# Bilinear interaction of 120 field pairs with per-pair weight and bias

A Trainium2 kernel in raw Bass, and a series of changes to it. Each change is traced through the code, then its result is given.

The batch is processed in two blocks of 1024 rows, and each block walks 64 groups of one or two field pairs in four steps of two 128-row tiles. The sync engine loads fields, weights and biases. The vector engine fetches the next field row into `unturned`, PE transposes it into a free PSUM slot, and the scalar and vector engines split it, like the weights, into a high and a low float32r part. PE accumulates three high/low products per chunk into `slots`, the vector engine multiplies by the partner field into `staged`, GPSIMD adds the bias and the scalar engine stores the result. Semaphores order the hand-overs, most of them with counts computed from the group number `g.seq`, the row number and the step `s`; `slot_drained` opens at 4 so that the first group finds its slots free.

## The reference

~~~python
import numpy as np
import jax
import jax.numpy as jnp
def _softmax(x, axis=-1):
    return jax.nn.softmax(x, axis=axis)
def _gelu(x):
    return jax.nn.gelu(x, approximate=True)
def _silu(x):
    return jax.nn.silu(x)
def _sigmoid(x):
    return jax.nn.sigmoid(x)
def _layernorm(x, axis=-1, eps=1e-05):
    m = jnp.mean(x, axis=axis, keepdims=True)
    v = jnp.var(x, axis=axis, keepdims=True)
    return (x - m) / jnp.sqrt(v + eps)
def _scatter_add(tgt, idx, src, axis=0):
    return tgt.at[idx].add(src)
def _segment_sum(src, seg, n):
    return jax.ops.segment_sum(src, seg, n)
kernel_name = 'mk_rec_standalone_d1_rec_r8_7e6605'
def setup_inputs(seed: int=0):
    np.random.seed(seed)
    _w = jnp.asarray
    def _rec_inputs():
        import jax
        import jax.numpy as jnp
        _rk = jax.random.key(seed)
        r_emb_inputs = 7.22013e-05 + 1.00017 * jax.random.normal(jax.random.fold_in(_rk, 1), (2048, 16, 256), jnp.float32)
        return r_emb_inputs
    r_emb_inputs = _rec_inputs()
    def _L0_rec_setup():
        import jax, jax.numpy as jnp
        import numpy as np
        NUM_FIELDS = 16
        EMBED = 256
        BATCH = 256
        NUM_PAIRS = NUM_FIELDS * (NUM_FIELDS - 1) // 2
        key = jax.random.key(seed)
        k1, k2, k3 = jax.random.split(key, 3)
        emb_inputs = jax.random.normal(k1, (BATCH, NUM_FIELDS, EMBED), dtype=jnp.float32)
        bound = 1.0 / np.sqrt(NUM_PAIRS)
        weight = jax.random.uniform(k2, (NUM_PAIRS, EMBED, EMBED), dtype=jnp.float32, minval=-bound, maxval=bound)
        bias = jax.random.uniform(k3, (NUM_PAIRS, EMBED), dtype=jnp.float32, minval=-bound, maxval=bound)
        return {'emb_inputs': emb_inputs, 'weight': weight, 'bias': bias}
    _L0_rec_all = _L0_rec_setup()
    _L0_rec_in = {k: v for k, v in _L0_rec_all.items() if k in ('weight', 'bias')}
    del _L0_rec_all
    return {'r_emb_inputs': r_emb_inputs, 'L0_rec_weight': _L0_rec_in['weight'], 'L0_rec_bias': _L0_rec_in['bias']}
def reference(r_emb_inputs, L0_rec_weight, L0_rec_bias):
    import jax
    import jax.numpy as jnp
    def _L0_rec_ref(emb_inputs, weight, bias):
        import jax, jax.numpy as jnp
        import numpy as np
        NUM_FIELDS = 16
        EMBED = 256
        BATCH = 256
        NUM_PAIRS = NUM_FIELDS * (NUM_FIELDS - 1) // 2
        row_idx, col_idx = np.triu_indices(NUM_FIELDS, k=1)
        p = emb_inputs[:, row_idx]
        q = emb_inputs[:, col_idx]
        out = jnp.einsum('bpe,pef->bpf', p, weight) * q + bias
        return out
    y = _L0_rec_ref(r_emb_inputs, L0_rec_weight, L0_rec_bias)
    return y
_drawn_inputs = setup_inputs
def setup_inputs(seed=0):
    import zlib
    import numpy as np
    out = dict(_drawn_inputs(seed))
    spreads = {}
    factors = {}
    for name, (base, spread) in spreads.items():
        noise = np.random.default_rng([zlib.crc32(name.encode()), seed]).standard_normal(out[name].shape)
        drawn = base * np.exp(spread * noise) if base else spread * noise
        out[name] = jnp.asarray(drawn.astype(out[name].dtype))
    for name, factor in factors.items():
        out[name] = (out[name] * factor).astype(out[name].dtype)
    return out
~~~

## The kernel

This version passes the check below.

~~~python
from contextlib import ExitStack, contextmanager
from typing import NamedTuple
import concourse.bass as bass
from concourse import mybir
F32 = mybir.dt.float32
F32R = mybir.dt.float32r
ALU = mybir.AluOpType
P = 128
FIELDS = 16
EMBED = 256
BATCH = 2048
PAIRS = FIELDS * (FIELDS - 1) // 2
BLOCKS = 2
TILES = BATCH // P // BLOCKS
STEP_TILES = 2
STEPS = TILES // STEP_TILES
CHUNKS = EMBED // P
HI, LO = 0, 1
ROWS = FIELDS - 1
EVEN_GROUPS = (FIELDS - 2) // 2
LAST_K = EVEN_GROUPS
BLOCK_GROUPS = (LAST_K + 1) ** 2
class Group(NamedTuple):
    seq: object
    before: object
    pair: object
    j: object
    width: int
    parity: int
    row: object
    next_i: object
    first: bool
    last: bool
class Walk:
    def __init__(self, eng):
        self.eng = eng
        self.seq = eng.alloc_register("groups_so_far")
        self.before = eng.alloc_register("group_before")
        self.pair = eng.alloc_register("pairs_so_far")
        eng.reg_mov(self.seq, 0)
        eng.reg_mov(self.before, 0)
    def bounded(self, value, high):
        return self.eng.bass.s_assert_within(value, 0, high, skip_runtime_bounds_check_because="the loops' ranges bound it")
    def start_block(self):
        self.eng.reg_mov(self.pair, 0)
    def one(self, group, blk, k, i, g, width, first=False, last=False):
        seq = self.eng.snap(self.bounded(self.eng.snap(self.seq), BLOCKS * BLOCK_GROUPS - 1))
        pair = self.eng.snap(self.bounded(self.eng.snap(self.pair), PAIRS - width))
        j = FIELDS - 1 if width == 1 else self.bounded(2 * k + i + 1 + 2 * g, FIELDS - width)
        before = self.eng.snap(self.before)
        group(Group(seq, before, pair, j, width, i, ROWS * blk + 2 * k + i, 2 * k + i + 1, first, last))
        self.eng.reg_mov(self.before, self.seq)
        self.eng.reg_add(self.seq, self.seq, 1)
        self.eng.reg_add(self.pair, self.pair, width)
    def row_pair(self, blk, k, group):
        if isinstance(k, int) and k == LAST_K:
            self.one(group, blk, k, 0, None, 1, last=True)
            return
        for i in range(2):
            self.one(group, blk, k, i, 0, 2, first=True)
            if not (isinstance(k, int) and k == LAST_K - 1):
                with self.eng.Fori(1, EVEN_GROUPS - k) as g:
                    self.one(group, blk, k, i, g, 2)
            if i == 0:
                self.one(group, blk, k, i, None, 1)
    def block(self, blk, group):
        with self.eng.Fori(0, LAST_K - 1) as k:
            self.row_pair(blk, k, group)
        self.row_pair(blk, LAST_K - 1, group)
        self.row_pair(blk, LAST_K, group)
def interaction_kernel(nc: bass.Bass, x: bass.AP, weight: bass.AP, bias: bass.AP, out: bass.AP):
    assert x.shape == (BATCH, FIELDS, EMBED) and weight.shape == (PAIRS, EMBED, EMBED)
    assert bias.shape == (PAIRS, EMBED) and out.shape == (BATCH, PAIRS, EMBED)
    with ExitStack() as ctx:
        def sbuf(name, shape, dtype):
            return ctx.enter_context(nc.sbuf_tensor(name, shape, dtype))
        def sem(name):
            return ctx.enter_context(nc.semaphore(name))
        rows = sbuf("rows", [P, TILES, FIELDS * EMBED], F32)
        turned = sbuf("turned", [P, 2, TILES, 2, CHUNKS, P], F32R)
        unturned = sbuf("unturned", [P, 2, STEP_TILES, EMBED], F32)
        w_raw = sbuf("w_raw", [P, 2, CHUNKS, EMBED], F32)
        w_split = sbuf("w_split", [P, 2, 2, 2, CHUNKS, EMBED], F32R)
        bias_all = sbuf("bias_all", [P, 2, 2 * EMBED], F32)
        staged = sbuf("staged", [P, STEPS, STEP_TILES, 2 * EMBED], F32)
        identity = sbuf("identity", [P, P], F32)
        slots = ctx.enter_context(nc.psum_tensor("slots", [P, STEPS, STEP_TILES, 2 * EMBED], F32))
        identity_zero = sem("identity_zero")
        identity_ready = sem("identity_ready")
        x_landed = sem("x_landed")
        w_landed = sem("w_landed")
        bias_landed = sem("bias_landed")
        w_hi_ready = sem("w_hi_ready")
        w_lo_ready = sem("w_lo_ready")
        unturned_ready = sem("unturned_ready")
        turned_psum = sem("turned_psum")
        turned_hi = sem("turned_hi")
        turned_lo = sem("turned_lo")
        matmul_done = sem("matmul_done")
        slot_drained = sem("slot_drained")
        bias_added = sem("bias_added")
        stored = [sem(f"stored_{s}") for s in range(STEPS)]
        x_cols = x.rearrange("(t p) n f -> p t (n f)", p=P)
        out_cols = out.rearrange("(t p) n f -> p t (n f)", p=P)
        w_rows = weight.rearrange("n (p c) f -> p n (c f)", c=CHUNKS)
        def step_tiles(s):
            return slice(STEP_TILES * s, STEP_TILES * (s + 1))
        def turning_slot(s):
            return (s + 2) % STEPS
        block = ctx.enter_context(nc.Block())
        @block.sync
        def _(sp):
            def load_fields(blk, m):
                if not (isinstance(m, int) and blk == 0 and m == 0):
                    sp.wait_ge(x_landed, 16 * (FIELDS // 2 * blk + m))
                sp.dma_start(rows[:, :, bass.ds(2 * EMBED * m, 2 * EMBED)],
                             x_cols[:, blk * TILES:(blk + 1) * TILES, bass.ds(2 * EMBED * m, 2 * EMBED)]
                             ).then_inc(x_landed, 16)
            earlier_bias_loads = sp.alloc_register("earlier_bias_loads")
            def load_group(g, start=False):
                sp.reg_mov(earlier_bias_loads, 16 * g.seq)
                if not start:
                    sp.wait_ge(w_lo_ready, g.seq)
                sp.dma_start(w_raw[:, 0:g.width].rearrange("p n c f -> p n (c f)"),
                             w_rows[:, bass.ds(g.pair, g.width), :]).then_inc(w_landed, 16)
                if start:
                    load_fields(0, 0)
                else:
                    sp.wait_ge(bias_added, STEPS * g.before)
                    sp.wait_ge(bias_landed, earlier_bias_loads)
                sp.dma_start(bias_all[:, bass.ds(g.seq % 2, 1), 0:g.width * EMBED],
                             bias[bass.ds(g.pair, g.width), :].rearrange("n f -> (n f)")
                             .unsqueeze(0).partition_broadcast(P)
                             ).then_inc(bias_landed, 16)
            def first_row_group(g):
                start = g.parity == 0 and g.first
                load_group(g, start)
                if g.parity == 0 and g.width == 2:
                    load_fields(0, 1 if start else walk.bounded((g.j + 1) // 2, FIELDS // 2 - 1))
            def row_pair_of_block_0(k):
                def load(g):
                    load_group(g)
                    if g.parity == 1 and g.first:
                        sp.wait_ge(slot_drained, STEPS * g.before)
                        load_fields(1, k - 1)
                walk.row_pair(0, k, load)
            def next_block_group(g):
                load_group(g)
                if g.parity == 0 and g.first:
                    sp.wait_ge(slot_drained, STEPS + STEPS * BLOCK_GROUPS)
                    load_fields(1, LAST_K - 1)
                    load_fields(1, LAST_K)
            walk = Walk(sp)
            walk.start_block()
            walk.row_pair(0, 0, first_row_group)
            with sp.Fori(1, LAST_K - 1) as k:
                row_pair_of_block_0(k)
            row_pair_of_block_0(LAST_K - 1)
            walk.row_pair(0, LAST_K, load_group)
            walk.start_block()
            walk.row_pair(1, 0, next_block_group)
            with sp.Fori(1, LAST_K - 1) as k:
                walk.row_pair(1, k, load_group)
            walk.row_pair(1, LAST_K - 1, load_group)
            walk.row_pair(1, LAST_K, load_group)
        @block.tensor
        def _(pe):
            def turn(row, s, parity):
                pe.wait_ge(unturned_ready, STEPS * row + s + 1)
                for t in range(STEP_TILES):
                    for c in range(CHUNKS):
                        at = P * (CHUNKS * t + c)
                        mm = pe.transpose(slots[:, turning_slot(s), 0, at:at + P],
                                          unturned[:, s % 2, t, c::CHUNKS], identity[:, :])
                mm.then_inc(turned_psum, 1)
            def group(g):
                cols = g.width * EMBED
                pe.wait_ge(w_hi_ready, g.seq + 1)
                pe.wait_ge(w_lo_ready, g.seq + 1)
                weights = w_split[:, bass.ds(g.seq % 2, 1)]
                for s in range(STEPS):
                    pe.wait_ge(slot_drained, STEPS * g.seq + s + 1)
                    turnings = STEPS * (g.row if g.first or g.last else g.row + 1)
                    turnings = turnings + turning_slot(s) + 1 if s < 2 else None
                    if g.first and s >= 2:
                        turnings = STEPS * (g.row + 1) + s - 1
                    if turnings is not None:
                        pe.wait_ge(turned_hi, turnings)
                        pe.wait_ge(turned_lo, turnings)
                    for t in range(STEP_TILES):
                        sums = slots[:, s, t, 0:cols]
                        for c in range(CHUNKS):
                            for part, parts in ((HI, (HI, LO)), (LO, (HI,))):
                                p = turned[:, g.parity, STEP_TILES * s + t, part, c, :]
                                for w in parts:
                                    mm = pe.matmul(sums, p,
                                                   weights[:, :, w, 0:g.width, c, :].rearrange("p o n f -> p (o n) f"),
                                                   start=(c == 0 and part == HI and w == HI),
                                                   stop=(c == CHUNKS - 1 and part == LO))
                    mm.then_inc(matmul_done, 1)
                    if g.first:
                        pe.wait_ge(slot_drained, STEPS * g.seq + s + 3)
                        turn(g.row + 1, s, 1 - g.parity)
            pe.wait_ge(identity_ready, 1)
            walk = Walk(pe)
            with pe.Fori(0, BLOCKS) as blk:
                walk.start_block()
                pe.wait_ge(slot_drained, STEPS + STEPS * BLOCK_GROUPS * blk)
                for s in range(STEPS):
                    turn(ROWS * blk, s, 0)
                walk.block(blk, group)
        @block.scalar
        def _(act):
            def split_turned(row, s, parity):
                act.wait_ge(turned_psum, STEPS * row + s + 1)
                nc.scalar.copy(turned[:, parity, step_tiles(s), HI].rearrange("p t c b -> p t (c b)"),
                               slots[:, turning_slot(s), 0, :].rearrange("p (t e) -> p t e", t=STEP_TILES)
                               ).then_inc(turned_hi, 1)
            def split_weights(seq, done):
                act.wait_ge(w_landed, 16 * (seq + 1))
                act.wait_ge(matmul_done, done)
                nc.scalar.copy(w_split[:, bass.ds(seq % 2, 1), HI].rearrange("p o n c f -> p (o n c f)"),
                               w_raw[:].rearrange("p n c f -> p (n c f)")).then_inc(w_hi_ready, 1)
            def store(blk, g, s):
                act.wait_ge(bias_added, STEPS * g.seq + s + 1)
                act.dma_start(out_cols[:, bass.ds(blk * TILES + STEP_TILES * s, STEP_TILES),
                                       bass.ds(g.pair * EMBED, g.width * EMBED)],
                              staged[:, s, :, 0:g.width * EMBED]).then_inc(stored[s], 16)
            walk = Walk(act)
            with act.Fori(0, BLOCKS) as blk:
                walk.start_block()
                def group(g):
                    if g.first:
                        split_turned(g.row + 1, 0, 1 - g.parity)
                    if not g.last:
                        split_weights(g.seq + 1, STEPS * g.seq)
                    for s in range(STEPS):
                        if g.first and s < STEPS - 1:
                            split_turned(g.row + 1, s + 1, 1 - g.parity)
                        store(blk, g, s)
                for s in range(STEPS):
                    split_turned(ROWS * blk, s, 0)
                split_weights(BLOCK_GROUPS * blk, STEPS * BLOCK_GROUPS * blk)
                walk.block(blk, group)
            for s in range(STEPS):
                act.wait_ge(stored[s], 16 * BLOCKS * BLOCK_GROUPS)
        @block.vector
        def _(dve):
            def fetch(i, s):
                nc.vector.tensor_copy(unturned[:, s % 2], rows[:, step_tiles(s), bass.ds(i * EMBED, EMBED)]
                                      ).then_inc(unturned_ready, 1)
            def split_turned(row, s, parity):
                dve.wait_ge(turned_hi, STEPS * row + s + 1)
                high = turned[:, parity, step_tiles(s), HI].rearrange("p t c b -> p t (c b)")
                nc.vector.tensor_tensor(turned[:, parity, step_tiles(s), LO].rearrange("p t c b -> p t (c b)"),
                                        slots[:, turning_slot(s), 0, :].rearrange("p (t e) -> p t e", t=STEP_TILES),
                                        high.bitcast(F32), ALU.subtract).then_inc(turned_lo, 1)
            def split_weights(seq):
                dve.wait_ge(w_hi_ready, seq + 1)
                half = w_split[:, bass.ds(seq % 2, 1)]
                nc.vector.tensor_tensor(half[:, :, LO].rearrange("p o n c f -> p (o n c f)"),
                                        w_raw[:].rearrange("p n c f -> p (n c f)"),
                                        half[:, :, HI].rearrange("p o n c f -> p (o n c f)").bitcast(F32),
                                        ALU.subtract).then_inc(w_lo_ready, 1)
            nc.vector.memset(staged[:, 0, 0, 0:2], 0.0).then_inc(slot_drained, STEPS)
            walk = Walk(dve)
            with dve.Fori(0, BLOCKS) as blk:
                walk.start_block()
                def group(g):
                    cols = g.width * EMBED
                    if g.first:
                        fetch(g.next_i, 0)
                        fetch(g.next_i, 1)
                    dve.wait_ge(x_landed, 16 * (FIELDS // 2 * blk + (g.j + g.width - 1) // 2 + 1))
                    for s in range(STEPS):
                        dve.wait_ge(matmul_done, STEPS * g.seq + s + 1)
                        dve.wait_ge(stored[s], 16 * g.seq)
                        nc.vector.tensor_tensor(staged[:, s, :, 0:cols], slots[:, s, :, 0:cols],
                                                rows[:, step_tiles(s), bass.ds(g.j * EMBED, cols)],
                                                ALU.mult).then_inc(slot_drained, 1)
                        if g.first and s >= 1:
                            split_turned(g.row + 1, s - 1, 1 - g.parity)
                            if s + 1 < STEPS:
                                fetch(g.next_i, s + 1)
                        if s == 1 and not g.last:
                            split_weights(g.seq + 1)
                    if g.first:
                        split_turned(g.row + 1, STEPS - 1, 1 - g.parity)
                dve.wait_ge(x_landed, 16 * (FIELDS // 2 * blk + 1))
                fetch(0, 0)
                fetch(0, 1)
                for s in range(STEPS):
                    split_turned(ROWS * blk, s, 0)
                    if s + 2 < STEPS:
                        fetch(0, s + 2)
                split_weights(BLOCK_GROUPS * blk)
                walk.block(blk, group)
        @block.gpsimd
        def _(pool):
            nc.gpsimd.memset(identity[:], 0.0).then_inc(identity_zero, 1)
            pool.wait_ge(identity_zero, 1)
            nc.gpsimd.affine_select(out=identity[:], in_=identity[:], compare_op=ALU.not_equal, fill=1.0,
                                    base=0, pattern=[[-1, P]], channel_multiplier=1).then_inc(identity_ready, 1)
            products = [pool.alloc_register(f"products_{n}") for n in range(2)]
            pool.reg_mov(products[0], STEPS + 1)
            def group(g):
                cols = g.width * EMBED
                biases = bias_all[:, bass.ds(g.seq % 2, 1), 0:cols].to_broadcast([P, STEP_TILES, cols])
                pool.wait_ge(bias_landed, 16 * (g.seq + 1))
                for s in range(STEPS):
                    pool.wait_ge(slot_drained, products[s % 2])
                    pool.reg_add(products[(s + 1) % 2], products[s % 2], 1)
                    nc.gpsimd.tensor_tensor(staged[:, s, :, 0:cols], staged[:, s, :, 0:cols], biases,
                                            ALU.add).then_inc(bias_added, 1)
            walk = Walk(pool)
            with pool.Fori(0, BLOCKS) as blk:
                walk.start_block()
                walk.block(blk, group)
def kernel(r_emb_inputs, L0_rec_weight, L0_rec_bias):
    import numpy as np
    import concourse.bacc as bacc
    from concourse.bass_utils import run_bass_kernel_spmd
    nc = bacc.Bacc("TRN2", target_bir_lowering=False, num_devices=1)
    arrays, aps = {}, []
    for name, a in (("x", r_emb_inputs), ("weight", L0_rec_weight), ("bias", L0_rec_bias)):
        a = np.ascontiguousarray(a)
        arrays[name] = a
        aps.append(nc.dram_tensor(name, a.shape, F32, kind="ExternalInput").ap())
    out = nc.dram_tensor("out", (BATCH, PAIRS, EMBED), F32, kind="ExternalOutput").ap()
    interaction_kernel(nc, *aps, out)
    return run_bass_kernel_spmd(nc, [arrays], core_ids=[0]).results[0]["out"]
~~~

## The check

Each version is built for the chip and then run in the instruction-level simulator with its race detector on. The run must end, and the outputs must be finite and agree with the reference within bounds. A version can fail by a data race (a PSUM bank conflict among them), a semaphore race, a deadlock, NaN or inf, wrong values, a read of memory that it has not written, or a refusal by the build. The simulator fills memory that was never written with NaN and refuses most reads of bytes that still belong to an earlier tile.

## Change 1, to the kernel above

~~~diff
--- before.py
+++ after.py
@@ -262,7 +262,7 @@
                                         w_raw[:].rearrange("p n c f -> p (n c f)"),
                                         half[:, :, HI].rearrange("p o n c f -> p (o n c f)").bitcast(F32),
                                         ALU.subtract).then_inc(w_lo_ready, 1)
-            nc.vector.memset(staged[:, 0, 0, 0:2], 0.0).then_inc(slot_drained, STEPS)
+            nc.vector.memset(w_raw[:], 0.0).then_inc(slot_drained, STEPS)
             walk = Walk(dve)
             with dve.Fori(0, BLOCKS) as blk:
                 walk.start_block()
@@ -302,11 +302,11 @@
             nc.gpsimd.affine_select(out=identity[:], in_=identity[:], compare_op=ALU.not_equal, fill=1.0,
                                     base=0, pattern=[[-1, P]], channel_multiplier=1).then_inc(identity_ready, 1)
             products = [pool.alloc_register(f"products_{n}") for n in range(2)]
-            pool.reg_mov(products[0], STEPS + 1)
             def group(g):
                 cols = g.width * EMBED
                 biases = bias_all[:, bass.ds(g.seq % 2, 1), 0:cols].to_broadcast([P, STEP_TILES, cols])
                 pool.wait_ge(bias_landed, 16 * (g.seq + 1))
+                pool.reg_mov(products[0], STEPS * g.seq + STEPS + 1)
                 for s in range(STEPS):
                     pool.wait_ge(slot_drained, products[s % 2])
                     pool.reg_add(products[(s + 1) % 2], products[s % 2], 1)
~~~

The vector engine's opening memset, which raises `slot_drained` by `STEPS`, now clears `w_raw` instead of two elements of `staged`, and the GPSIMD engine sets `products[0]` from `g.seq` in every group. Two things are to be checked: whether `products[0]` holds the count of the group's first product each time it is set, and whether the memset of `w_raw` is ordered against the first weight load.

`Walk.one` calls `group` before `self.eng.reg_add(self.seq, self.seq, 1)`, so the first group sees `g.seq` 0. `slot_drained` holds 4 from the memset and gains 4 products per group, so the first product of group `g.seq` brings it to 4 + 4 * `g.seq` + 1. `pool.reg_mov(products[0], STEPS * g.seq + STEPS + 1)` writes that number, so the first place holds.

`nc.vector.memset(w_raw[:], 0.0)` is the vector engine's first instruction and writes all 1024 elements of each partition. The sync engine's first group has parity 0 and `first`, so `start` is true and `load_group` skips `sp.wait_ge(w_lo_ready, g.seq)`. Only register work precedes its weight load, whose width of 2 covers the same 1024 elements.

The memset raises only `slot_drained`, and the sync engine first waits on that semaphore in row pair 1. No line orders the two writes of `w_raw`. A memset that lands second leaves zeros where the weights belong.

Verdict: it fails with a data race.

Result: the version failed with a data race.

~~~text
RaceCondition: Single-core race (core 0)
WRITE(w_raw) without proper synchronization with prior op WRITE(w_raw) which is DVE instruction #1, but this WRITE is only synchronized with DVE instructions through #0. The current op is SDMA packets on HWDGE queue of SP (qSPDynamicHW) engines 0,1,2,3,4,5,6,7,8,9,10,11,12,13,14,15 (#0 on engine 0).
Prior Instruction I-3116 : DVE Memset out=[dt.float32@w_raw_set:[[1024, 128], [1, 1024]]] mode=Const constant=0  update:S[slot_drained]+=4
[cut]
~~~

## Change 2, to the kernel above

~~~diff
--- before.py
+++ after.py
@@ -278,14 +278,12 @@
                         nc.vector.tensor_tensor(staged[:, s, :, 0:cols], slots[:, s, :, 0:cols],
                                                 rows[:, step_tiles(s), bass.ds(g.j * EMBED, cols)],
                                                 ALU.mult).then_inc(slot_drained, 1)
-                        if g.first and s >= 1:
-                            split_turned(g.row + 1, s - 1, 1 - g.parity)
-                            if s + 1 < STEPS:
-                                fetch(g.next_i, s + 1)
+                        if g.first:
+                            split_turned(g.row + 1, s, 1 - g.parity)
+                            if s + 2 < STEPS:
+                                fetch(g.next_i, s + 2)
                         if s == 1 and not g.last:
                             split_weights(g.seq + 1)
-                    if g.first:
-                        split_turned(g.row + 1, STEPS - 1, 1 - g.parity)
                 dve.wait_ge(x_landed, 16 * (FIELDS // 2 * blk + 1))
                 fetch(0, 0)
                 fetch(0, 1)
~~~

In a row's first group the vector engine now calls `split_turned` for step `s` right after product `s`, and `fetch` for step `s + 2` follows it. Two things are to be checked: whether `turned_hi` for step `s` can be raised without anything the vector engine does later, and whether `fetch` overwrites a half of `unturned` only after its transposes have read it.

Product `s` waits for `matmul_done` at 4 * `g.seq` + s + 1, so PE has passed that step's matmuls. PE's next wait needs `slot_drained` at 4 * `g.seq` + s + 3, and product `s` has brought it to 4 * `g.seq` + s + 5. `turn` also needs fetch `s`: 0 and 1 open the group, 2 and 3 follow `split_turned` 0 and 1. On the scalar engine `split_turned` 1 stands behind `split_weights(g.seq + 1, STEPS * g.seq)`, whose weight load needs `w_lo_ready` at `g.seq` + 1, raised before this group. `split_turned` 2 and 3 stand behind `store` 0 and 1, whose products are done. Nothing later on the vector engine is needed.

`fetch` of step `s + 2` writes `unturned[:, s % 2]` and follows the `turned_hi` wait in `split_turned`. The scalar copy behind that count waited on `turned_psum`, raised by the last of step `s`'s four transposes. The Trainium skill, "TensorE: Matmul & The Clock Gate", states that matmuls complete in program order, so all four have read their half.

Verdict: it passes the check.

Result: the version passed the check.

## Change 3, on top of change 2

~~~diff
--- before.py
+++ after.py
@@ -126,7 +126,7 @@
                 if start:
                     load_fields(0, 0)
                 else:
-                    sp.wait_ge(bias_added, STEPS * g.before)
+                    sp.wait_ge(bias_added, STEPS + STEPS * g.before)
                     sp.wait_ge(bias_landed, earlier_bias_loads)
                 sp.dma_start(bias_all[:, bass.ds(g.seq % 2, 1), 0:g.width * EMBED],
                              bias[bass.ds(g.pair, g.width), :].rearrange("n f -> (n f)")
@@ -222,7 +222,7 @@
                 nc.scalar.copy(w_split[:, bass.ds(seq % 2, 1), HI].rearrange("p o n c f -> p (o n c f)"),
                                w_raw[:].rearrange("p n c f -> p (n c f)")).then_inc(w_hi_ready, 1)
             def store(blk, g, s):
-                act.wait_ge(bias_added, STEPS * g.seq + s + 1)
+                act.wait_ge(bias_added, STEPS + STEPS * g.seq + s + 1)
                 act.dma_start(out_cols[:, bass.ds(blk * TILES + STEP_TILES * s, STEP_TILES),
                                        bass.ds(g.pair * EMBED, g.width * EMBED)],
                               staged[:, s, :, 0:g.width * EMBED]).then_inc(stored[s], 16)
@@ -233,17 +233,17 @@
                     if g.first:
                         split_turned(g.row + 1, 0, 1 - g.parity)
                     if not g.last:
-                        split_weights(g.seq + 1, STEPS * g.seq)
+                        split_weights(g.seq + 1, STEPS + STEPS * g.seq)
                     for s in range(STEPS):
                         if g.first and s < STEPS - 1:
                             split_turned(g.row + 1, s + 1, 1 - g.parity)
                         store(blk, g, s)
                 for s in range(STEPS):
                     split_turned(ROWS * blk, s, 0)
-                split_weights(BLOCK_GROUPS * blk, STEPS * BLOCK_GROUPS * blk)
+                split_weights(BLOCK_GROUPS * blk, STEPS + STEPS * BLOCK_GROUPS * blk)
                 walk.block(blk, group)
             for s in range(STEPS):
-                act.wait_ge(stored[s], 16 * BLOCKS * BLOCK_GROUPS)
+                act.wait_ge(stored[s], 16 + 16 * BLOCKS * BLOCK_GROUPS)
         @block.vector
         def _(dve):
             def fetch(i, s):
@@ -262,7 +262,10 @@
                                         w_raw[:].rearrange("p n c f -> p (n c f)"),
                                         half[:, :, HI].rearrange("p o n c f -> p (o n c f)").bitcast(F32),
                                         ALU.subtract).then_inc(w_lo_ready, 1)
-            nc.vector.memset(staged[:, 0, 0, 0:2], 0.0).then_inc(slot_drained, STEPS)
+            for count in (slot_drained, matmul_done, bias_added):
+                nc.vector.memset(staged[:, 0, 0, 0:2], 0.0).then_inc(count, STEPS)
+            for s in range(STEPS):
+                nc.vector.memset(staged[:, 0, 0, 0:2], 0.0).then_inc(stored[s], 16)
             walk = Walk(dve)
             with dve.Fori(0, BLOCKS) as blk:
                 walk.start_block()
@@ -273,8 +276,8 @@
                         fetch(g.next_i, 1)
                     dve.wait_ge(x_landed, 16 * (FIELDS // 2 * blk + (g.j + g.width - 1) // 2 + 1))
                     for s in range(STEPS):
-                        dve.wait_ge(matmul_done, STEPS * g.seq + s + 1)
-                        dve.wait_ge(stored[s], 16 * g.seq)
+                        dve.wait_ge(matmul_done, STEPS + STEPS * g.seq + s + 1)
+                        dve.wait_ge(stored[s], 16 + 16 * g.seq)
                         nc.vector.tensor_tensor(staged[:, s, :, 0:cols], slots[:, s, :, 0:cols],
                                                 rows[:, step_tiles(s), bass.ds(g.j * EMBED, cols)],
                                                 ALU.mult).then_inc(slot_drained, 1)
~~~

Opening memsets of `staged[:, 0, 0, 0:2]` now also raise `matmul_done`, `bias_added` and each `stored[s]`, and the waits on these semaphores grow by the same amounts. Two things are to be checked: whether every wait on the three counts is shifted by what its memset adds, and whether the memsets' writes to the same bytes of `staged` are ordered among themselves.

`matmul_done` now starts from 4, and its waits are 4 higher: `dve.wait_ge(matmul_done, STEPS + STEPS * g.seq + s + 1)` and both calls of the scalar engine's `split_weights`. `bias_added` starts from 4, and the waits in `load_group` and `store` each gain `STEPS`. Each `stored[s]` starts from 16, matched by `16 + 16 * g.seq` and `16 + 16 * BLOCKS * BLOCK_GROUPS`. `slot_drained` keeps the 4 it had. The counts agree.

The two loops issue three and then four memsets, all into `staged[:, 0, 0, 0:2]`, the same 8 bytes of each partition. No `dve.wait_ge` stands between them. The second memset, which raises `matmul_done`, writes the bytes that the first wrote, and the first raised only `slot_drained`, on which the vector engine never waits.

A place further down the queue is not a semaphore wait, so the race detector finds two unordered writes of `staged`. All seven memsets write 0.0, so the order of this pair does not change the bytes, but the check counts it as a data race.

Verdict: it fails with a data race.

Result: the version failed with a data race.

~~~text
RaceCondition: Single-core race (core 0)
WRITE(staged) without proper synchronization with prior op WRITE(staged) which is DVE instruction #1, but this WRITE is only synchronized with DVE instructions through #0.
Prior Instruction I-3188 : DVE Memset out=[dt.float32@staged_set:[[4096, 128], [1, 2]]] mode=Const constant=0  update:S[slot_drained]+=4
Current Instruction I-3189 : DVE Memset out=[dt.float32@staged_set:[[4096, 128], [1, 2]]] mode=Const constant=0  update:S[matmul_done]+=4
~~~

## Change 4, to the kernel above

~~~diff
--- before.py
+++ after.py
@@ -83,6 +83,7 @@
         w_split = sbuf("w_split", [P, 2, 2, 2, CHUNKS, EMBED], F32R)
         bias_all = sbuf("bias_all", [P, 2, 2 * EMBED], F32)
         staged = sbuf("staged", [P, STEPS, STEP_TILES, 2 * EMBED], F32)
+        begun = sbuf("begun", [P, 3 + STEPS, 2], F32)
         identity = sbuf("identity", [P, P], F32)
         slots = ctx.enter_context(nc.psum_tensor("slots", [P, STEPS, STEP_TILES, 2 * EMBED], F32))
         identity_zero = sem("identity_zero")
@@ -126,7 +127,7 @@
                 if start:
                     load_fields(0, 0)
                 else:
-                    sp.wait_ge(bias_added, STEPS * g.before)
+                    sp.wait_ge(bias_added, STEPS + STEPS * g.before)
                     sp.wait_ge(bias_landed, earlier_bias_loads)
                 sp.dma_start(bias_all[:, bass.ds(g.seq % 2, 1), 0:g.width * EMBED],
                              bias[bass.ds(g.pair, g.width), :].rearrange("n f -> (n f)")
@@ -222,7 +223,7 @@
                 nc.scalar.copy(w_split[:, bass.ds(seq % 2, 1), HI].rearrange("p o n c f -> p (o n c f)"),
                                w_raw[:].rearrange("p n c f -> p (n c f)")).then_inc(w_hi_ready, 1)
             def store(blk, g, s):
-                act.wait_ge(bias_added, STEPS * g.seq + s + 1)
+                act.wait_ge(bias_added, STEPS + STEPS * g.seq + s + 1)
                 act.dma_start(out_cols[:, bass.ds(blk * TILES + STEP_TILES * s, STEP_TILES),
                                        bass.ds(g.pair * EMBED, g.width * EMBED)],
                               staged[:, s, :, 0:g.width * EMBED]).then_inc(stored[s], 16)
@@ -233,17 +234,17 @@
                     if g.first:
                         split_turned(g.row + 1, 0, 1 - g.parity)
                     if not g.last:
-                        split_weights(g.seq + 1, STEPS * g.seq)
+                        split_weights(g.seq + 1, STEPS + STEPS * g.seq)
                     for s in range(STEPS):
                         if g.first and s < STEPS - 1:
                             split_turned(g.row + 1, s + 1, 1 - g.parity)
                         store(blk, g, s)
                 for s in range(STEPS):
                     split_turned(ROWS * blk, s, 0)
-                split_weights(BLOCK_GROUPS * blk, STEPS * BLOCK_GROUPS * blk)
+                split_weights(BLOCK_GROUPS * blk, STEPS + STEPS * BLOCK_GROUPS * blk)
                 walk.block(blk, group)
             for s in range(STEPS):
-                act.wait_ge(stored[s], 16 * BLOCKS * BLOCK_GROUPS)
+                act.wait_ge(stored[s], 16 + 16 * BLOCKS * BLOCK_GROUPS)
         @block.vector
         def _(dve):
             def fetch(i, s):
@@ -262,7 +263,10 @@
                                         w_raw[:].rearrange("p n c f -> p (n c f)"),
                                         half[:, :, HI].rearrange("p o n c f -> p (o n c f)").bitcast(F32),
                                         ALU.subtract).then_inc(w_lo_ready, 1)
-            nc.vector.memset(staged[:, 0, 0, 0:2], 0.0).then_inc(slot_drained, STEPS)
+            for n, count in enumerate((slot_drained, matmul_done, bias_added)):
+                nc.vector.memset(begun[:, n], 0.0).then_inc(count, STEPS)
+            for s in range(STEPS):
+                nc.vector.memset(begun[:, 3 + s], 0.0).then_inc(stored[s], 16)
             walk = Walk(dve)
             with dve.Fori(0, BLOCKS) as blk:
                 walk.start_block()
@@ -273,8 +277,8 @@
                         fetch(g.next_i, 1)
                     dve.wait_ge(x_landed, 16 * (FIELDS // 2 * blk + (g.j + g.width - 1) // 2 + 1))
                     for s in range(STEPS):
-                        dve.wait_ge(matmul_done, STEPS * g.seq + s + 1)
-                        dve.wait_ge(stored[s], 16 * g.seq)
+                        dve.wait_ge(matmul_done, STEPS + STEPS * g.seq + s + 1)
+                        dve.wait_ge(stored[s], 16 + 16 * g.seq)
                         nc.vector.tensor_tensor(staged[:, s, :, 0:cols], slots[:, s, :, 0:cols],
                                                 rows[:, step_tiles(s), bass.ds(g.j * EMBED, cols)],
                                                 ALU.mult).then_inc(slot_drained, 1)
~~~

Opening memsets into a new buffer `begun` raise `slot_drained`, `matmul_done`, `bias_added` and each `stored[s]`, and the waits on the last three grow to match. Two things are to be checked: whether each opening increment is ordered before the increments that other engines or DMAs make on its semaphore, and whether every wait on a raised semaphore still names the same event.

The seven memsets stand first in the vector engine's queue, which the Trainium skill, "PSUM — Partial Sum Buffer", gives as strict FIFO. PE raises `matmul_done` only after `pe.wait_ge(w_lo_ready, g.seq + 1)`, and `w_lo_ready` comes from `split_weights`, later in that queue. GPSIMD raises `bias_added` only after `slot_drained` reaches 5, the memset's 4 plus the first product. A store raises `stored[s]` only after its `bias_added` wait. Each opening increment therefore comes first on its semaphore. The memsets fill seven separate rows of `begun` and share no bytes.

After step `s` of group `g.seq`, `matmul_done` is 4 + 4 * `g.seq` + s + 1, which is the product's wait; `split_weights` waits for 4 plus four per finished group. For `bias_added`, `store` waits for 4 + 4 * `g.seq` + s + 1 and `load_group` for 4 + 4 * `g.before`. `stored[s]` holds 16 + 16 * `g.seq` after `g.seq` stores and 16 + 16 * 128 at the end. `slot_drained` still opens at 4, so its waits need no shift. Every wait names its old event.

Verdict: it passes the check.

Result: the version passed the check.

## Change 5, on top of change 4

~~~diff
--- before.py
+++ after.py
@@ -282,14 +282,12 @@
                         nc.vector.tensor_tensor(staged[:, s, :, 0:cols], slots[:, s, :, 0:cols],
                                                 rows[:, step_tiles(s), bass.ds(g.j * EMBED, cols)],
                                                 ALU.mult).then_inc(slot_drained, 1)
-                        if g.first and s >= 1:
-                            split_turned(g.row + 1, s - 1, 1 - g.parity)
-                            if s + 1 < STEPS:
-                                fetch(g.next_i, s + 1)
+                        if g.first:
+                            split_turned(g.row + 1, s, 1 - g.parity)
+                            if s + 2 < STEPS:
+                                fetch(g.next_i, s + 2)
                         if s == 1 and not g.last:
                             split_weights(g.seq + 1)
-                    if g.first:
-                        split_turned(g.row + 1, STEPS - 1, 1 - g.parity)
                 dve.wait_ge(x_landed, 16 * (FIELDS // 2 * blk + 1))
                 fetch(0, 0)
                 fetch(0, 1)
~~~

In a row's first group the vector engine now runs `split_turned` for step `s` directly after product `s`, then `fetch` for step `s + 2`. Two things are to be checked: whether the half of `unturned` that `fetch` writes has already been transposed, and whether the scalar engine can reach its `split_turned` of step `s` while the vector engine waits there on `turned_hi`.

`fetch` of step `s + 2` writes `unturned[:, s % 2]`, the half that held step `s`. It is issued after `split_turned(g.row + 1, s, 1 - g.parity)`, which waits for `turned_hi` at 4 * (`g.row` + 1) + s + 1. The scalar copy that raises this count waited for `turned_psum` at the same number, and PE attaches that increment to the last of step `s`'s four transposes, which complete in program order. The half has been read. Steps 0 and 1 of the following row are fetched after `split_turned` 2 and 3 of this one.

For `split_turned` 0 the scalar engine stands behind the previous group's stores, whose products are done. For step 1 it also passes `split_weights`: `matmul_done` at 4 + 4 * `g.seq` means groups before `g.seq`, and the weight load needs `w_lo_ready` at `g.seq` + 1, raised before this group. Steps 2 and 3 follow `store` 0 and 1, which need products 0 and 1. PE's `turn` needs `slot_drained` at 4 * `g.seq` + s + 3, and product `s` made it 4 * `g.seq` + s + 5. No circle closes.

Verdict: it passes the check.

Result: the version passed the check.

## Change 6, to the kernel above

~~~diff
--- before.py
+++ after.py
@@ -126,7 +126,7 @@
                 if start:
                     load_fields(0, 0)
                 else:
-                    sp.wait_ge(bias_added, STEPS * g.before)
+                    sp.wait_ge(bias_added, STEPS + STEPS * g.before)
                     sp.wait_ge(bias_landed, earlier_bias_loads)
                 sp.dma_start(bias_all[:, bass.ds(g.seq % 2, 1), 0:g.width * EMBED],
                              bias[bass.ds(g.pair, g.width), :].rearrange("n f -> (n f)")
~~~

Before each bias load after the first, the sync engine now waits for `STEPS` more increments of `bias_added`, up to the last add of group `g.before`. Two things are to be checked: whether group `g.before` can finish its adds using only loads issued ahead of this wait, and whether the loads queued behind the wait are needed by no engine on which those adds depend.

`Walk.one` gives group n a `g.before` of n - 1, so for group n the wait asks for 4 * n adds, all those of groups 0 to n - 1. Issued ahead of it are weight loads 0 to n and bias loads 0 to n - 1. In row 0, `load_fields(0, ...)` for pair `(g.j + 1) // 2` follows `load_group` in the same call, so group n - 1 has the partner fields that its product waits for in `x_landed`. The products of group n - 1 also need the stores of group n - 2, which rest on older loads. The adds can finish.

During group n - 1 the scalar engine and, at `s == 1`, the vector engine split weights n; for n = 64 they do so after that group. That load stands ahead of the wait, and its own `w_lo_ready` count of n was raised before group n - 1 began. Behind the wait stand bias load n, weight load n + 1 and later fields. Weights n + 1 are asked for no earlier than group n, which both engines reach after their work for group n - 1. At n = 64, block 1's remaining fields serve only block 1. No circle closes.

Verdict: it passes the check.

Result: the version passed the check.

## Change 7, on top of change 5

~~~diff
--- before.py
+++ after.py
@@ -127,7 +127,7 @@
                 if start:
                     load_fields(0, 0)
                 else:
-                    sp.wait_ge(bias_added, STEPS + STEPS * g.before)
+                    sp.wait_ge(bias_added, STEPS * g.before)
                     sp.wait_ge(bias_landed, earlier_bias_loads)
                 sp.dma_start(bias_all[:, bass.ds(g.seq % 2, 1), 0:g.width * EMBED],
                              bias[bass.ds(g.pair, g.width), :].rearrange("n f -> (n f)")
~~~

The sync engine's wait before a bias load returns to `STEPS * g.before`, while the opening memset still raises `bias_added` by `STEPS`. Two things are to be checked: whether the adds that read the target half of `bias_all` have finished before the load writes it, and whether the `bias_added` waits in `store` agree with the count the memset starts.

The load for group n writes half n % 2 of `bias_all`, which the adds of group n - 2 read, and `g.before` is n - 1. `bias_added` opens at 4 from the memset, so a count of 4 * (n - 1) is reached with 4 * (n - 2) adds, which end with group n - 3. Take n = 2: the wait asks for 4, which the memset alone supplies, and the load may write half 0 while group 0's four adds still read it.

The sync engine's other waits do not cover those adds. `bias_landed` at 32 counts earlier loads. `w_lo_ready` at 2 follows the split of weights 1, which the vector engine issues after product 1 of group 0 with no wait on a GPSIMD add. Nothing orders those four adds before the load.

`store` waits for `STEPS + STEPS * g.seq + s + 1`, the memset's 4 plus every add through step `s`, so that place agrees. The fault is the race on `bias_all`: group 2's bias can replace group 0's under its adds.

Verdict: it fails with a data race.

Result: the version failed with a data race.

~~~text
RaceCondition: Single-core race (core 0)
WRITE(bias_all) without proper synchronization with prior op READ(bias_all) which is Pool instruction #10, but this WRITE is only synchronized with Pool instructions through #7. The current op is SDMA packets on HWDGE queue of SP (qSPDynamicHW) engines 0,1,2,3,4,5,6,7,8,9,10,11,12,13,14,15 (#8 on engine 0).
Prior Instruction I-4000 :  PL TensorTensor out=[dt.float32@staged_set+1024:[[4096, 128], [1, 1024]]] in=[dt.float32@staged_set+1024:[[4096, 128], [1, 1024]], dt.float32@bias_all_set:R[Pool_tmp_3996][[1024, 128], [0, 2], [1, 512]]] op=AluOpType.add  update:S[bias_added]++1
[cut]
~~~
